# A change to a kernel

A Trainium2 kernel in raw Bass. Each change is traced through the code before it is run; then its result is given, and at the end why.

## The inputs

The reference program's inputs, by name, type and shape:

~~~text
r_dense_features: float32 [2048, 128]
ids: int32 [2048, 26]
tbl_0: float32 [1250, 128]
tbl_1: float32 [1250, 128]
tbl_2: float32 [12500, 128]
tbl_3: float32 [12500, 128]
tbl_4: float32 [12500, 128]
tbl_5: float32 [12500, 128]
tbl_6: float32 [1250, 128]
tbl_7: float32 [1250, 128]
tbl_8: float32 [1000, 128]
tbl_9: float32 [1000, 128]
tbl_10: float32 [1000, 128]
tbl_11: float32 [125000, 128]
tbl_12: float32 [1250, 128]
tbl_13: float32 [1000, 128]
tbl_14: float32 [1250, 128]
tbl_15: float32 [1250, 128]
tbl_16: float32 [12500, 128]
tbl_17: float32 [12500, 128]
tbl_18: float32 [1250, 128]
tbl_19: float32 [1000, 128]
tbl_20: float32 [12500, 128]
tbl_21: float32 [1000, 128]
tbl_22: float32 [12500, 128]
tbl_23: float32 [1250, 128]
tbl_24: float32 [1250, 128]
tbl_25: float32 [1250, 128]
W_top1: float32 [607, 512]
b_top1: float32 [512]
W_top2: float32 [512, 256]
b_top2: float32 [256]
W_top3: float32 [256, 1]
~~~

## The kernel

This version passes the check below.

~~~python
import numpy as np
import concourse.bass as bass
from concourse import mybir
from contextlib import ExitStack
F32 = mybir.dt.float32
F32R = mybir.dt.float32r
I32 = mybir.dt.int32
ACT = mybir.ActivationFunctionType
ALU = mybir.AluOpType
BATCH, DIM, TABLES = 2048, 128, 26
FEATURES = TABLES + 1
HID1, HID2 = 512, 256
PAIRS = FEATURES * (FEATURES - 1) // 2
P = 128
TILE, CHUNK_TILES = P, 2
TILES = BATCH // TILE
CHUNK = TILE * CHUNK_TILES
CHUNKS = BATCH // CHUNK
MEMBERS = 4
GROUPS = TILE // MEMBERS
CHUNK_GROUPS = GROUPS * CHUNK_TILES
GROUP_COLS = MEMBERS * FEATURES
BATCH_GROUPS = 4
GRAM_BATCHES = GROUPS // BATCH_GROUPS
TURNS = [([8, 9], 8), ([10, 13], 8), ([19, 21], 8), ([0, 1], 10)]
PICKED = [f for of_turn, _ in TURNS for f in of_turn]
PARTS_OF = {f: parts for of_turn, parts in TURNS for f in of_turn}
GATHERED = [f for f in range(TABLES) if f not in PICKED]
NT = len(TURNS)
PICK_ITEMS = [(turn, part) for turn, (_, parts) in enumerate(TURNS) for part in range(parts)]
PICKS = len(PICK_ITEMS)
PICK_END = [sum(parts for _, parts in TURNS[:turn + 1]) for turn in range(NT)]
PART_KINDS = sorted(set(PARTS_OF.values()))
PART_AT = {f: sum(PARTS_OF[g] for g in PICKED[:n]) for n, f in enumerate(PICKED)}
ALL_PARTS = sum(PARTS_OF[f] for f in PICKED)
RING = 4
ID_SLOTS = 6
UNIT_SIZES = [4, 4, 4, 3, 3]
NU = len(UNIT_SIZES)
UNIT_END = [sum(UNIT_SIZES[:u + 1]) for u in range(NU)]
UNITS = [GATHERED[UNIT_END[u] - UNIT_SIZES[u]:UNIT_END[u]] for u in range(NU)]
ROW_SLOTS = 5
PLACE = {f: 1 + n for n, f in enumerate(GATHERED + PICKED)}
EMB_SLOTS = 3
SHIFTS = (FEATURES - 1) // 2
PAIR_TILES = 3
PAIR_F = FEATURES // PAIR_TILES
PAIR_ROWS = SHIFTS * PAIR_F
WRAP_F = FEATURES - SHIFTS
H1_TILES, H2_TILES = HID1 // P, HID2 // P
ACCS = H1_TILES + H2_TILES + 1
LAST_K = [PAIR_TILES] * H1_TILES + [H1_TILES - 1] * H2_TILES + [H2_TILES - 1]
MLP_ITEMS = [(acc, k) for acc in range(ACCS) for k in range(LAST_K[acc] + 1)]
SPANS = [(c * CHUNK, CHUNK) for c in range(CHUNKS - 1)] + [((TILES - 2 + j) * TILE, TILE) for j in range(2)]
LAST_Q = len(SPANS) - 2
SCRATCH_DMAS = 2 * MEMBERS
ODD_PICKS, SECOND_PICKS = 5, 20
L1_ITEMS = [(acc, k) for acc, k in MLP_ITEMS if acc < H1_TILES]
L2_ITEMS = [(acc, k) for acc, k in MLP_ITEMS if H1_TILES <= acc < ACCS - 1]
L3_ITEMS = [(acc, k) for acc, k in MLP_ITEMS if acc == ACCS - 1]
def merge(*lists):
    keyed = [((n + 0.5) / len(x), i, v) for i, x in enumerate(lists) for n, v in enumerate(x)]
    return [v for _, _, v in sorted(keyed, key=lambda k: k[:2])]
def turn_tables(turn):
    n0 = PICKED.index(TURNS[turn][0][0])
    return range(n0, n0 + len(TURNS[turn][0]))
def columns(event):
    kind, which = event[0], event[1:]
    if kind == "pairs":
        return 0
    if kind == "gram":
        return 4 * BATCH_GROUPS * GROUP_COLS
    if kind == "pick":
        return 2 * len(TURNS[PICK_ITEMS[which[1]][0]][0]) * CHUNK
    q, (acc, k) = which
    return (3 if acc < H1_TILES and k > 0 else 4) * SPANS[q][1]
def layers(q):
    return [[("mlp", q, m) for m in of_layer] for of_layer in (L1_ITEMS, L2_ITEMS, L3_ITEMS)]
def filler(t):
    gram = [("gram", t - 1, b) for b in range(GRAM_BATCHES)]
    if t % 2 == 0:
        first = ODD_PICKS if t > 2 else SECOND_PICKS
        picks = [("pick", t // 2, n) for n in range(first, PICKS)]
        return picks[:2] + gram + picks[2:]
    c = (t + 1) // 2
    first = ODD_PICKS if t > 1 else SECOND_PICKS
    picks = [("pick", c, n) for n in range(first)] if c < CHUNKS else []
    if t == 1:
        return picks[:2] + gram + picks[2:]
    q = (t - 3) // 2
    one, two, three = layers(q)
    split = [("pairs", q, k) for k in range(PAIR_TILES)]
    return picks[:1] + split + gram + one + picks[1:3] + two + picks[3:] + three
def schedule():
    out = [("table", n) for n in turn_tables(0)]
    for u in range(NU):
        out.append(("unit", 0, u))
        if u < NT:
            picks = [("pick", 0, n) for n in range(PICK_END[u - 1] if u else 0, PICK_END[u])]
            tables = [("table", n) for n in turn_tables(u + 1)] if u + 1 < NT else []
            out += picks[:2] + tables + picks[2:]
    out.append(("weights",))
    for t in range(1, TILES):
        items = filler(t)
        total = sum(columns(x) for x in items)
        done, u = 0, 0
        for x in items:
            out.append(x)
            done += columns(x)
            while u < NU - 1 and done * UNIT_END[-1] >= total * UNIT_END[u]:
                out.append(("unit", t, u))
                u += 1
        out += [("unit", t, v) for v in range(u, NU)]
    out += [("gram", TILES - 1, b) for b in range(GRAM_BATCHES)] + [("write",)]
    for q in range(LAST_Q, LAST_Q + 2):
        out += [("pairs", q, k) for k in range(PAIR_TILES)] + sum(layers(q), [])
    return out
def one_hots_at(event):
    if event[0] != "pick":
        return []
    i = PICKS * event[1] + event[2] + RING
    return [i] if i < PICKS * CHUNKS else []
def build(nc, gathered_ids, picked_ids, x_t, x_p, tables, w_pairs, w_dense_a, w_dense_b, b1, w2, b2, w3, eye, row_of, out):
    ids_t = gathered_ids.rearrange("(t p) f -> p t f", p=P)
    picked_ids_c = picked_ids.rearrange("n (c m) -> c n m", m=CHUNK)
    events = schedule()
    scratch = nc.dram_tensor("gram_scratch", [2, FEATURES + SHIFTS, FEATURES, MEMBERS, CHUNK_GROUPS], F32).ap()
    last_scratch = nc.dram_tensor("last_scratch", [2, FEATURES + SHIFTS, FEATURES, MEMBERS, GROUPS], F32).ap()
    with ExitStack() as ctx:
        def sb(name, shape, dt=F32):
            return ctx.enter_context(nc.sbuf_tensor(name, shape, dt))
        def pb(name):
            return ctx.enter_context(nc.psum_tensor(name, [P, 512], F32))
        def sem(name):
            return ctx.enter_context(nc.semaphore(name))
        index = sb("index", [P, TILES, len(GATHERED)], I32)
        rows = sb("rows", [P, ROW_SLOTS, 4, DIM])
        x_tile = sb("x_tile", [P, 2, TILE])
        emb = sb("emb", [P, EMB_SLOTS, GROUPS, FEATURES, MEMBERS])
        halves = sb("halves", [P, 2, ALL_PARTS * DIM], F32R)
        row_sb = sb("row_sb", [P, len(PART_KINDS), max(PART_KINDS)])
        ids_sb = sb("ids_sb", [P, ID_SLOTS, 2 * CHUNK], I32)
        one_hot = sb("one_hot", [P, RING, 2 * CHUNK], F32R)
        gram = sb("gram", [P, MEMBERS, FEATURES, CHUNK_GROUPS])
        raw_pairs = sb("raw_pairs", [PAIR_ROWS, PAIR_TILES, CHUNK])
        pairs = sb("pairs", [PAIR_ROWS, 2, PAIR_TILES, CHUNK], F32R)
        wp = sb("wp", [PAIR_ROWS, 2, PAIR_TILES, HID1], F32R)
        x_mlp = sb("x_mlp", [P, CHUNK])
        wx_sb = sb("wx_sb", [P, HID1])
        w2_sb = sb("w2_sb", [P, H1_TILES, HID2])
        w3_sb = sb("w3_sb", [P, H2_TILES])
        b1_sb = sb("b1_sb", [P, H1_TILES])
        b2_sb = sb("b2_sb", [P, H2_TILES])
        eye_sb = sb("eye_sb", [P, P])
        hidden = sb("hidden", [P, H1_TILES + H2_TILES, CHUNK])
        h1, h2 = hidden[:, 0:H1_TILES], hidden[:, H1_TILES:]
        y_row = h1[0:1, 0, :]
        gram_flat = gram[:].rearrange("r s g q -> r (s g q)")
        tile_cols = MEMBERS * FEATURES * GROUPS
        last_gram = [gram_flat[:, j * tile_cols:(j + 1) * tile_cols].rearrange(
            "r (s g q) -> r s g q", s=MEMBERS, g=FEATURES) for j in range(2)]
        spare = emb[:, EMB_SLOTS - 1].rearrange("d q f s -> d (q f s)")
        raw_tables = []
        for f in PICKED:
            home, first = (spare, TURNS[NT - 1][0][0]) if f in TURNS[NT - 1][0] else (gram_flat, PICKED[0])
            at = (PART_AT[f] - PART_AT[first]) * DIM
            raw_tables.append(home[:, at:at + PARTS_OF[f] * DIM])
        raw_wp = hidden[0:PAIR_ROWS].rearrange("r m n -> r (m n)").rearrange("r (k n) -> r k n", k=PAIR_TILES)
        wxb_at = PART_AT[TURNS[NT - 1][0][0]] * DIM
        wxb_sb = gram_flat[:, wxb_at:wxb_at + HID1]
        unit_ps = [pb(f"unit_ps{i}") for i in range(2)]
        gram_ps = [pb(f"gram_ps{i}") for i in range(2)]
        mlp_ps = [pb(f"mlp_ps{i}") for i in range(2)]
        turn_ps = [pb(f"turn_ps{i}") for i in range(2)]
        index_in = [sem(f"index_in{i}") for i in range(2)]
        ids_in = [sem(f"ids_in{i}") for i in range(ID_SLOTS)]
        table_in = [sem(f"table_in{n}") for n in range(len(PICKED))]
        high_split, low_split = sem("high_split"), sem("low_split")
        row_in, eye_in, wp_in, weights_in = sem("row_in"), sem("eye_in"), sem("wp_in"), sem("weights_in")
        wp_high, wp_split, dense_summed = sem("wp_high"), sem("wp_split"), sem("dense_summed")
        x_in, x_placed = [sem(f"x_in{i}") for i in range(2)], sem("x_placed")
        gathered = [sem(f"gathered{i}") for i in range(ROW_SLOTS)]
        unit_ready, unit_taken = sem("unit_ready"), sem("unit_taken")
        one_hot_ready, one_hot_used, turn_taken = sem("one_hot_ready"), sem("one_hot_used"), sem("turn_taken")
        gram_ready, gram_taken = sem("gram_ready"), sem("gram_taken")
        scratch_out, last_out = sem("scratch_out"), sem("last_out")
        x_mlp_in, pairs_in = sem("x_mlp_in"), [sem(f"pairs_in{k}") for k in range(PAIR_TILES)]
        pairs_high, pairs_split = sem("pairs_high"), sem("pairs_split")
        mlp_ready, mlp_taken, y_out = sem("mlp_ready"), sem("mlp_taken"), sem("y_out")
        WEIGHT_DMAS = 6
        def table_half(half, n):
            at = PART_AT[PICKED[n]] * DIM
            return halves[:, half, at:at + PARTS_OF[PICKED[n]] * DIM]
        def emb_place(t, place, n):
            return emb[:, t % EMB_SLOTS, :, place:place + n, :].rearrange("d q f s -> d f q s")
        def landed(n):
            return 16 * sum(UNIT_SIZES[m % NU] for m in range(n % ROW_SLOTS, n + 1, ROW_SLOTS))
        def write_members(engine, own, to, members, written):
            for s in members:
                engine.dma_start(to[0:FEATURES, :, s], own[s:GROUP_COLS:MEMBERS, s]).then_inc(written, 16)
                engine.dma_start(to[FEATURES:, WRAP_F:, s],
                                 own[s:MEMBERS * SHIFTS:MEMBERS, s, WRAP_F:]).then_inc(written, 16)
        block = ctx.enter_context(nc.Block())
        @block.sync
        def _(sp):
            def load_ids(c, turn):
                n = NT * c + turn
                if n >= ID_SLOTS:
                    before, of = divmod(n - ID_SLOTS, NT)
                    sp.wait_ge(one_hot_ready, PICKS * before + PICK_END[of])
                n0, n1 = turn_tables(turn)[0], turn_tables(turn)[-1] + 1
                sp.dma_start(ids_sb[:, n % ID_SLOTS, :].rearrange("p (a m) -> p a m", m=CHUNK),
                             picked_ids_c[c][n0:n1].unsqueeze(0).broadcast_to([P, n1 - n0, CHUNK])
                             ).then_inc(ids_in[n % ID_SLOTS], 16)
            def load_table(n):
                f = PICKED[n]
                sp.dma_start(raw_tables[n], tables[f].rearrange("(p r) d -> p (r d)", r=PARTS_OF[f])
                             ).then_inc(table_in[n], 16)
            def load_x(t):
                if t >= 2:
                    sp.wait_ge(x_placed, t - 1)
                sp.dma_start(x_tile[:, t % 2, :], x_t[:, t * TILE:(t + 1) * TILE]).then_inc(x_in[t % 2], 16)
            def read_pairs(of, groups, col):
                n = MEMBERS * groups
                row = FEATURES * n
                for k in range(PAIR_TILES):
                    first = of[1 + PAIR_F * k, PAIR_F * k, 0, :]
                    src = bass.AP(tensor=first.tensor, offset=first.offset,
                                  ap=[[row, SHIFTS], [row + n, PAIR_F], [1, n]])
                    sp.dma_start(raw_pairs[:, k, col:col + n], src
                                 ).then_inc(pairs_in[k], 16)
            def bounce(c):
                sp.wait_ge(gram_taken, GRAM_BATCHES * CHUNK_TILES * (c + 1))
                write_members(sp, gram, scratch[c % 2], range(MEMBERS), scratch_out)
                if c:
                    sp.wait_ge(mlp_ready, ACCS * (c - 1) + H1_TILES)
                sp.dma_start(x_mlp[:, :], x_p[:, c * CHUNK:(c + 1) * CHUNK]).then_inc(x_mlp_in, 16)
                sp.wait_ge(scratch_out, 16 * SCRATCH_DMAS * (c + 1))
                read_pairs(scratch[c % 2], CHUNK_GROUPS, 0)
            def bounce_tile(j):
                sp.wait_ge(gram_taken, GRAM_BATCHES * (TILES - 1 + j))
                write_members(sp, last_gram[j], last_scratch[j], range(2) if j else range(MEMBERS),
                              last_out if j else scratch_out)
                if j == 0:
                    sp.wait_ge(mlp_ready, ACCS * (LAST_Q - 1) + H1_TILES)
                    sp.dma_start(x_mlp[:, :], x_p[:, (CHUNKS - 1) * CHUNK:]).then_inc(x_mlp_in, 16)
                if j == 0:
                    sp.wait_ge(scratch_out, 16 * SCRATCH_DMAS * CHUNKS)
                else:
                    sp.wait_ge(last_out, 16 * SCRATCH_DMAS)
                    for k in range(PAIR_TILES):
                        sp.wait_ge(pairs_in[k], 16 * CHUNKS)
                read_pairs(last_scratch[j], GROUPS, j * TILE)
            def store(q):
                at, n = SPANS[q]
                sp.wait_ge(mlp_taken, ACCS * (q + 1))
                sp.dma_start(out[0:1, at:at + n], y_row[:, 0:n]).then_inc(y_out, 16)
            sp.dma_start(index[:, 0, :], ids_t[:, 0, :]).then_inc(index_in[0], 16)
            for turn in range(NT):
                for n in turn_tables(turn):
                    load_table(n)
                load_ids(0, turn)
                if turn == 0:
                    sp.dma_start(index[:, 1:, :], ids_t[:, 1:, :]).then_inc(index_in[1], 16)
            for t in range(2):
                load_x(t)
            sp.dma_start(raw_wp, w_pairs).then_inc(wp_in, 16)
            for n in range(NT, ID_SLOTS):
                load_ids(*divmod(n, NT))
            for dst, src in ((wx_sb[:], w_dense_a), (wxb_sb, w_dense_b), (w2_sb[:], w2), (w3_sb[:], w3),
                             (b1_sb[:], b1), (b2_sb[:], b2)):
                sp.dma_start(dst, src).then_inc(weights_in, 16)
            for t in range(1, TILES):
                if t + 1 < TILES:
                    load_x(t + 1)
                if t % 2:
                    if t < TILES - 1:
                        load_ids((t + 1) // 2, NT - 2)
                        load_ids((t + 1) // 2, NT - 1)
                    if t == TILES - 1:
                        bounce_tile(0)
                        store(LAST_Q - 1)
                else:
                    bounce(t // 2 - 1)
                    if t >= 4:
                        store(t // 2 - 2)
                    if t // 2 + 1 < CHUNKS:
                        load_ids(t // 2 + 1, 0)
                        load_ids(t // 2 + 1, 1)
            bounce_tile(1)
            store(LAST_Q)
            store(LAST_Q + 1)
            sp.wait_ge(y_out, 16 * len(SPANS))
        @block.gpsimd
        def _(pool):
            for t in range(TILES):
                if t < 2:
                    pool.wait_ge(index_in[t], 16)
                for u, unit in enumerate(UNITS):
                    n = NU * t + u
                    if n >= ROW_SLOTS:
                        pool.wait_ge(unit_ready, n - ROW_SLOTS + 1)
                    for a, f in enumerate(unit):
                        nc.gpsimd.indirect_dma_start(
                            out=rows[:, n % ROW_SLOTS, a, :], out_offset=None, in_=tables[f],
                            in_offset=bass.IndirectOffsetOnAxis(ap=index[:, t, PLACE[f] - 1:PLACE[f]], axis=0),
                        ).then_inc(gathered[n % ROW_SLOTS], 16)
        @block.tensor
        def _(pe):
            def unit(t, u):
                n = NU * t + u
                pe.wait_ge(gathered[n % ROW_SLOTS], landed(n))
                if n >= 2:
                    pe.wait_ge(unit_taken, n - 1)
                for a in range(UNIT_SIZES[u]):
                    last = nc.tensor.transpose(unit_ps[n % 2][:, a * TILE:(a + 1) * TILE],
                                               rows[:, n % ROW_SLOTS, a, :], eye_sb[:, :])
                last.then_inc(unit_ready, 1)
            def gram_batch(t, b):
                if b == 0:
                    pe.wait_ge(unit_taken, NU * (t + 1))
                    pe.wait_ge(x_placed, t + 1)
                    pe.wait_ge(turn_taken, NT * (t // CHUNK_TILES + 1))
                n = GRAM_BATCHES * t + b
                if n >= 2:
                    pe.wait_ge(gram_taken, n - 1)
                for a in range(BATCH_GROUPS):
                    q = b * BATCH_GROUPS + a
                    group = emb[:, t % EMB_SLOTS, q].rearrange("d f s -> d (f s)")
                    last = nc.tensor.matmul(gram_ps[n % 2][0:GROUP_COLS, a * GROUP_COLS:(a + 1) * GROUP_COLS],
                                            group, group, start=True, stop=True)
                last.then_inc(gram_ready, 1)
            def pick(c, n):
                turn, part = PICK_ITEMS[n]
                of_turn, parts = TURNS[turn]
                if part == 0:
                    if c == 0:
                        pe.wait_ge(low_split, turn_tables(turn)[-1] + 1)
                    if NT * c + turn >= 2:
                        pe.wait_ge(turn_taken, NT * c + turn - 1)
                pe.wait_ge(one_hot_ready, PICKS * c + n + 1)
                for a, f in enumerate(of_turn):
                    at = (PART_AT[f] + part) * DIM
                    for half in range(2):
                        last = nc.tensor.matmul(
                            turn_ps[(NT * c + turn) % 2][:, a * CHUNK:(a + 1) * CHUNK], halves[:, half, at:at + DIM],
                            one_hot[:, (PICKS * c + n) % RING, a * CHUNK:(a + 1) * CHUNK],
                            start=(part == 0 and a == 0 and half == 0),
                            stop=(part == parts - 1 and a == len(of_turn) - 1 and half == 1),
                            skip_group_check=True)
                last.then_inc(one_hot_used, 1)
            def products(q, acc, k):
                at, n = SPANS[q]
                col = TILE if q == LAST_Q + 1 else 0
                if acc < H1_TILES:
                    m = slice(acc * P, (acc + 1) * P)
                    if k == 0:
                        return [(wx_sb[:, m], x_mlp[:, col:col + n])]
                    high, low = pairs[:, 0, k - 1, col:col + n], pairs[:, 1, k - 1, col:col + n]
                    return [(wp[:, 0, k - 1, m], high), (wp[:, 0, k - 1, m], low), (wp[:, 1, k - 1, m], high)]
                if acc < H1_TILES + H2_TILES:
                    m = acc - H1_TILES
                    return [(w2_sb[:, k, m * P:(m + 1) * P], h1[:, k, 0:n])]
                return [(w3_sb[:, k:k + 1], h2[:, k, 0:n])]
            def mlp_item(q, acc, k):
                done = ACCS * q
                if acc == 0 and k == 0:
                    pe.wait_ge(x_mlp_in, 16 * (min(q, LAST_Q) + 1))
                    if q == 0:
                        pe.wait_ge(weights_in, 16 * WEIGHT_DMAS)
                        pe.wait_ge(dense_summed, 1)
                        pe.wait_ge(wp_split, 1)
                if acc == 0 and k > 0:
                    pe.wait_ge(pairs_split, PAIR_TILES * q + k)
                if k == 0 and done + acc >= 2:
                    pe.wait_ge(mlp_taken, done + (acc if acc in (H1_TILES, ACCS - 1) else acc - 1))
                n = SPANS[q][1]
                o = mlp_ps[(done + acc) % 2][0:(1 if acc == ACCS - 1 else P), 0:n]
                pieces = products(q, acc, k)
                for i, (lhs, rhs) in enumerate(pieces):
                    last = nc.tensor.matmul(o, lhs, rhs, start=(k == 0 and i == 0),
                                            stop=(k == LAST_K[acc] and i == len(pieces) - 1))
                if k == LAST_K[acc]:
                    last.then_inc(mlp_ready, 1)
            pe.wait_ge(eye_in, 16)
            for kind, *which in events:
                if kind == "unit":
                    unit(*which)
                elif kind == "gram":
                    gram_batch(*which)
                elif kind == "pick":
                    pick(*which)
                elif kind == "mlp":
                    mlp_item(which[0], *which[1])
        @block.scalar
        def _(act):
            def take_unit(t, u):
                n, size = NU * t + u, UNIT_SIZES[u]
                if u == 0:
                    if t == EMB_SLOTS - 1:
                        act.wait_ge(low_split, len(PICKED))
                    if t >= EMB_SLOTS:
                        act.wait_ge(gram_ready, GRAM_BATCHES * (t - EMB_SLOTS + 1))
                act.wait_ge(unit_ready, n + 1)
                nc.scalar.copy(emb_place(t, PLACE[UNITS[u][0]], size),
                               unit_ps[n % 2][:, 0:size * TILE].rearrange("d (f q s) -> d f q s", f=size, s=MEMBERS)
                               ).then_inc(unit_taken, 1)
                if u == NU - 1:
                    act.wait_ge(x_in[t % 2], 16 * (t // 2 + 1))
                    nc.scalar.copy(emb_place(t, 0, 1)[:, 0],
                                   x_tile[:, t % 2, :].rearrange("d (q s) -> d q s", s=MEMBERS)).then_inc(x_placed, 1)
            def take_batch(t, b):
                n = GRAM_BATCHES * t + b
                act.wait_ge(gram_ready, n + 1)
                last = t >= TILES - CHUNK_TILES
                if b == 0 and t % CHUNK_TILES == 0 and t:
                    act.wait_ge(scratch_out, 16 * SCRATCH_DMAS * (t // CHUNK_TILES))
                if n == 0:
                    act.wait_ge(low_split, turn_tables(NT - 1)[0])
                    act.wait_ge(dense_summed, 1)
                to = last_gram[t % CHUNK_TILES] if last else gram
                q0 = b * BATCH_GROUPS + (0 if last else t % CHUNK_TILES * GROUPS)
                nc.scalar.copy(to[0:GROUP_COLS, :, :, q0:q0 + BATCH_GROUPS],
                               gram_ps[n % 2][0:GROUP_COLS, 0:BATCH_GROUPS * GROUP_COLS].rearrange(
                                   "r (q g s) -> r s g q", q=BATCH_GROUPS, s=MEMBERS)).then_inc(gram_taken, 1)
            def take_turn(c, turn):
                size, place = len(TURNS[turn][0]), PLACE[TURNS[turn][0][0]]
                act.wait_ge(one_hot_used, PICKS * c + PICK_END[turn])
                if c == 1 and turn == 0:
                    act.wait_ge(low_split, len(PICKED))
                if c and turn == 0:
                    act.wait_ge(gram_ready, GRAM_BATCHES * (CHUNK_TILES * c + 2 - EMB_SLOTS))
                src = turn_ps[(NT * c + turn) % 2][:, 0:size * CHUNK].rearrange(
                    "d (f j q s) -> d f j q s", f=size, j=CHUNK_TILES, s=MEMBERS)
                for j in range(CHUNK_TILES):
                    last = nc.scalar.copy(emb_place(CHUNK_TILES * c + j, place, size), src[:, :, j])
                last.then_inc(turn_taken, 1)
            def take_acc(q, acc):
                act.wait_ge(mlp_ready, ACCS * q + acc + 1)
                n = SPANS[q][1]
                src = mlp_ps[(ACCS * q + acc) % 2]
                if acc == 0 and q:
                    act.wait_ge(y_out, 16 * q)
                if acc == 0 and q == 0:
                    act.wait_ge(wp_split, 1)
                if acc < H1_TILES:
                    nc.scalar.activation(h1[:, acc, 0:n], src[:, 0:n], ACT.Relu,
                                         bias=b1_sb[:, acc:acc + 1]).then_inc(mlp_taken, 1)
                elif acc < ACCS - 1:
                    m = acc - H1_TILES
                    nc.scalar.activation(h2[:, m, 0:n], src[:, 0:n], ACT.Relu,
                                         bias=b2_sb[:, m:m + 1]).then_inc(mlp_taken, 1)
                else:
                    nc.scalar.copy(y_row[:, 0:n], src[0:1, 0:n]).then_inc(mlp_taken, 1)
            act.dma_start(row_sb[:], row_of).then_inc(row_in, 16)
            act.dma_start(eye_sb[:, :], eye).then_inc(eye_in, 16)
            def cast_table(n):
                act.wait_ge(table_in[n], 16)
                nc.scalar.copy(table_half(0, n), raw_tables[n]).then_inc(high_split, 1)
            for kind, *which in events:
                if kind == "table":
                    cast_table(*which)
                elif kind == "unit":
                    take_unit(*which)
                elif kind == "gram":
                    take_batch(*which)
                elif kind == "pick" and which[1] + 1 in PICK_END:
                    take_turn(which[0], PICK_END.index(which[1] + 1))
                elif kind == "mlp" and which[1][1] == LAST_K[which[1][0]]:
                    take_acc(which[0], which[1][0])
                elif kind == "write":
                    act.wait_ge(gram_taken, GRAM_BATCHES * TILES)
                    write_members(act, last_gram[1], last_scratch[1], range(2, MEMBERS), last_out)
        @block.vector
        def _(dve):
            def build_one_hot(i):
                c, n = divmod(i, PICKS)
                turn, part = PICK_ITEMS[n]
                of_turn, parts = TURNS[turn]
                slot = (NT * c + turn) % ID_SLOTS
                if part == 0:
                    dve.wait_ge(ids_in[slot], 16 * ((NT * c + turn) // ID_SLOTS + 1))
                if i >= RING:
                    dve.wait_ge(one_hot_used, i + 1 - RING)
                size = len(of_turn) * CHUNK
                kind = PART_KINDS.index(parts)
                nc.vector.tensor_scalar(one_hot[:, i % RING, 0:size], ids_sb[:, slot, 0:size],
                                        row_sb[:, kind, part:part + 1], None, ALU.is_equal).then_inc(one_hot_ready, 1)
            def split_table(n):
                dve.wait_ge(high_split, n + 1)
                nc.vector.tensor_tensor(table_half(1, n), raw_tables[n],
                                        table_half(0, n).bitcast(F32), ALU.subtract).then_inc(low_split, 1)
            def split_weights():
                dve.wait_ge(weights_in, 16 * WEIGHT_DMAS)
                nc.vector.tensor_tensor(wx_sb[:, :], wx_sb[:, :], wxb_sb, ALU.add).then_inc(dense_summed, 1)
                dve.wait_ge(wp_in, 16)
                nc.vector.tensor_copy(wp[:, 0], raw_wp).then_inc(wp_high, 1)
                dve.wait_ge(wp_high, 1)
                nc.vector.tensor_tensor(wp[:, 1], raw_wp, wp[:, 0].bitcast(F32),
                                        ALU.subtract).then_inc(wp_split, 1)
            def split_pairs(q, k):
                n = SPANS[q][1]
                col = TILE if q == LAST_Q + 1 else 0
                whole, high = raw_pairs[:, k, col:col + n], pairs[:, 0, k, col:col + n]
                dve.wait_ge(pairs_in[k], 16 * (q + 1))
                nc.vector.tensor_copy(high, whole).then_inc(pairs_high, 1)
                dve.wait_ge(pairs_high, PAIR_TILES * q + k + 1)
                nc.vector.tensor_tensor(pairs[:, 1, k, col:col + n], whole, high.bitcast(F32),
                                        ALU.subtract).then_inc(pairs_split, 1)
            dve.wait_ge(row_in, 16)
            for i in range(RING):
                build_one_hot(i)
            for event in events:
                for i in one_hots_at(event):
                    build_one_hot(i)
                if event[0] == "table":
                    split_table(event[1])
                elif event[0] == "weights":
                    split_weights()
                elif event[0] == "pairs":
                    split_pairs(*event[1:])
def pair_rows():
    feature_at = [0] + [1 + f for f in GATHERED + PICKED]
    index = {}
    for i in range(FEATURES):
        for j in range(i + 1, FEATURES):
            index[i, j] = len(index)
    found = np.zeros((PAIR_ROWS, PAIR_TILES), np.int64)
    for k in range(PAIR_TILES):
        for d in range(SHIFTS):
            for n in range(PAIR_F):
                f = PAIR_F * k + n
                a, b = feature_at[f], feature_at[(f + d + 1) % FEATURES]
                found[d * PAIR_F + n, k] = index[min(a, b), max(a, b)]
    return found
def sample_order():
    order = []
    for at, n in SPANS:
        order += [at + MEMBERS * q + s for s in range(MEMBERS) for q in range(n // MEMBERS)]
    return np.array(order)
def kernel(**inputs):
    import concourse.bacc as bacc
    from concourse.bass_utils import run_bass_kernel_spmd
    a = {k: np.ascontiguousarray(v) for k, v in inputs.items()}
    w1 = a["W_top1"]
    order = sample_order()
    row_of = np.zeros((P, len(PART_KINDS), max(PART_KINDS)), np.float32)
    for kind, parts in enumerate(PART_KINDS):
        row_of[:, kind, :parts] = np.arange(P * parts).reshape(P, parts)
    arrays = {
        "gathered_ids": np.ascontiguousarray(a["ids"][:, GATHERED]),
        "picked_ids": np.ascontiguousarray(a["ids"][:, PICKED].T),
        "x_t": np.ascontiguousarray(a["r_dense_features"].T),
        "x_p": np.ascontiguousarray(a["r_dense_features"][order].T),
        "w_pairs": np.ascontiguousarray(w1[DIM:DIM + PAIRS][pair_rows()]),
        "w_dense_a": np.ascontiguousarray(w1[:DIM]),
        "w_dense_b": np.ascontiguousarray(w1[DIM + PAIRS:]),
        "b1": np.ascontiguousarray(a["b_top1"].reshape(H1_TILES, P).T),
        "w2": np.ascontiguousarray(a["W_top2"].reshape(H1_TILES, P, HID2).transpose(1, 0, 2)),
        "b2": np.ascontiguousarray(a["b_top2"].reshape(H2_TILES, P).T),
        "w3": np.ascontiguousarray(a["W_top3"].reshape(H2_TILES, P).T),
        "eye": np.eye(P, dtype=np.float32),
        "row_of": row_of,
    }
    for f in range(TABLES):
        table = a[f"tbl_{f}"]
        if f in PICKED:
            blank = np.zeros((P * PARTS_OF[f] - table.shape[0], DIM), np.float32)
            table = np.concatenate([table, blank])
        arrays[f"tbl_{f}"] = table
    nc = bacc.Bacc("TRN2", target_bir_lowering=False, num_devices=1)
    ap = {k: nc.dram_tensor(k, v.shape, mybir.dt.from_np(v.dtype), kind="ExternalInput").ap()
          for k, v in arrays.items()}
    out = nc.dram_tensor("y", (1, BATCH), F32, kind="ExternalOutput").ap()
    build(nc, ap["gathered_ids"], ap["picked_ids"], ap["x_t"], ap["x_p"], [ap[f"tbl_{f}"] for f in range(TABLES)],
          ap["w_pairs"], ap["w_dense_a"], ap["w_dense_b"], ap["b1"], ap["w2"], ap["b2"], ap["w3"], ap["eye"],
          ap["row_of"], out)
    r = run_bass_kernel_spmd(nc, [arrays], core_ids=[0])
    y = np.asarray(r.results[0]["y"]).reshape(BATCH)
    return y[np.argsort(order)].reshape(BATCH, 1)
~~~

## The check

Each version is built for the chip and then run in the instruction-level simulator with its race detector on. The run must end, and the outputs must be finite and agree with the reference within bounds. A version can fail by a data race, a semaphore race, a deadlock, NaN or inf, wrong values, a read of memory that it has not written, or a refusal by the build. The simulator fills memory that was never written with NaN and refuses most reads of bytes that still belong to an earlier tile.

## Change 1, to the kernel above

~~~diff
--- before.py
+++ after.py
@@ -54,7 +54,7 @@
 SPANS = [(c * CHUNK, CHUNK) for c in range(CHUNKS - 1)] + [((TILES - 2 + j) * TILE, TILE) for j in range(2)]
 LAST_Q = len(SPANS) - 2
 SCRATCH_DMAS = 2 * MEMBERS
-ODD_PICKS, SECOND_PICKS = 5, 20
+ODD_PICKS, SECOND_PICKS = 12, 20
 L1_ITEMS = [(acc, k) for acc, k in MLP_ITEMS if acc < H1_TILES]
 L2_ITEMS = [(acc, k) for acc, k in MLP_ITEMS if H1_TILES <= acc < ACCS - 1]
 L3_ITEMS = [(acc, k) for acc, k in MLP_ITEMS if acc == ACCS - 1]
@@ -138,7 +138,7 @@
         x_tile = sb("x_tile", [P, 2, TILE])
         emb = sb("emb", [P, EMB_SLOTS, GROUPS, FEATURES, MEMBERS])
         halves = sb("halves", [P, 2, ALL_PARTS * DIM], F32R)
-        row_sb = sb("row_sb", [P, len(PART_KINDS), max(PART_KINDS)])
+        row_sb = sb("row_sb", [P, len(PART_KINDS) * max(PART_KINDS)])
         ids_sb = sb("ids_sb", [P, ID_SLOTS, 2 * CHUNK], I32)
         one_hot = sb("one_hot", [P, RING, 2 * CHUNK], F32R)
         gram = sb("gram", [P, MEMBERS, FEATURES, CHUNK_GROUPS])
@@ -171,12 +171,13 @@
         unit_ps = [pb(f"unit_ps{i}") for i in range(2)]
         gram_ps = [pb(f"gram_ps{i}") for i in range(2)]
         mlp_ps = [pb(f"mlp_ps{i}") for i in range(2)]
+        row_ps = gram_ps[1][:, BATCH_GROUPS * GROUP_COLS:BATCH_GROUPS * GROUP_COLS + len(PART_KINDS) * max(PART_KINDS)]
         turn_ps = [pb(f"turn_ps{i}") for i in range(2)]
         index_in = [sem(f"index_in{i}") for i in range(2)]
         ids_in = [sem(f"ids_in{i}") for i in range(ID_SLOTS)]
         table_in = [sem(f"table_in{n}") for n in range(len(PICKED))]
         high_split, low_split = sem("high_split"), sem("low_split")
-        row_in, eye_in, wp_in, weights_in = sem("row_in"), sem("eye_in"), sem("wp_in"), sem("weights_in")
+        row_in, row_placed, eye_in, wp_in, weights_in = sem("row_in"), sem("row_placed"), sem("eye_in"), sem("wp_in"), sem("weights_in")
         wp_high, wp_split, dense_summed = sem("wp_high"), sem("wp_split"), sem("dense_summed")
         x_in, x_placed = [sem(f"x_in{i}") for i in range(2)], sem("x_placed")
         gathered = [sem(f"gathered{i}") for i in range(ROW_SLOTS)]
@@ -281,12 +282,12 @@
                         bounce_tile(0)
                         store(LAST_Q - 1)
                 else:
+                    if t // 2 + 1 < CHUNKS:
+                        load_ids(t // 2 + 1, 0)
+                        load_ids(t // 2 + 1, 1)
                     bounce(t // 2 - 1)
                     if t >= 4:
                         store(t // 2 - 2)
-                    if t // 2 + 1 < CHUNKS:
-                        load_ids(t // 2 + 1, 0)
-                        load_ids(t // 2 + 1, 1)
             bounce_tile(1)
             store(LAST_Q)
             store(LAST_Q + 1)
@@ -452,7 +453,7 @@
                                          bias=b2_sb[:, m:m + 1]).then_inc(mlp_taken, 1)
                 else:
                     nc.scalar.copy(y_row[:, 0:n], src[0:1, 0:n]).then_inc(mlp_taken, 1)
-            act.dma_start(row_sb[:], row_of).then_inc(row_in, 16)
+            act.dma_start(row_sb[:], row_of.rearrange("p k n -> p (k n)")).then_inc(row_in, 16)
             act.dma_start(eye_sb[:, :], eye).then_inc(eye_in, 16)
             def cast_table(n):
                 act.wait_ge(table_in[n], 16)
@@ -483,9 +484,10 @@
                 if i >= RING:
                     dve.wait_ge(one_hot_used, i + 1 - RING)
                 size = len(of_turn) * CHUNK
-                kind = PART_KINDS.index(parts)
-                nc.vector.tensor_scalar(one_hot[:, i % RING, 0:size], ids_sb[:, slot, 0:size],
-                                        row_sb[:, kind, part:part + 1], None, ALU.is_equal).then_inc(one_hot_ready, 1)
+                at = PART_KINDS.index(parts) * max(PART_KINDS) + part
+                nc.vector.tensor_tensor(one_hot[:, i % RING, 0:size], ids_sb[:, slot, 0:size],
+                                        row_ps[:, at:at + 1].broadcast_to([P, size]),
+                                        ALU.is_equal).then_inc(one_hot_ready, 1)
             def split_table(n):
                 dve.wait_ge(high_split, n + 1)
                 nc.vector.tensor_tensor(table_half(1, n), raw_tables[n],
@@ -508,6 +510,8 @@
                 nc.vector.tensor_tensor(pairs[:, 1, k, col:col + n], whole, high.bitcast(F32),
                                         ALU.subtract).then_inc(pairs_split, 1)
             dve.wait_ge(row_in, 16)
+            nc.vector.tensor_copy(row_ps, row_sb[:, :]).then_inc(row_placed, 1)
+            dve.wait_ge(row_placed, 1)
             for i in range(RING):
                 build_one_hot(i)
             for event in events:
~~~

### Trace

1. The hunks, in the diff's order.
- `ODD_PICKS` 5 → 12: moves pick events between odd and even fillers; touches `one_hot`, `ids_sb`, `turn_ps`.
- `row_sb` becomes `[P, 2*10]`, flat, same 80 bytes per partition.
- New `row_ps`: a view of `gram_ps[1]`, columns 432 to 451.
- New semaphore `row_placed`.
- In `sp`, for even t, two `load_ids` calls move ahead of `bounce`.
- The DMA source of `row_sb` is rearranged to match.
- `build_one_hot` becomes a `tensor_tensor` whose second input is `row_ps[:, at:at + 1].broadcast_to([P, size])`.
- The vector prologue gains a `tensor_copy` into `row_ps` and a wait.

2. `ODD_PICKS`. `PICK_END` is [8, 16, 24, 34], and `PICKS` is 34. For odd t from 3 to 13 the filler carries picks 0 to 11, and for even t > 2 picks 12 to 33; t = 1 and t = 2 keep 20. Every pick still occurs once, in order. Can the earlier turn 0 completion deadlock? `take_turn(c, 0)` waits for `GRAM_BATCHES * (CHUNK_TILES * c + 2 - EMB_SLOTS)`, which is 8(2c−1). For c = 2 that is 24, the grams of tiles 0 to 2. Tile 2's gram is in filler 3, and the order there is `picks[:1] + split + gram + one + picks[1:3] + two + picks[3:] + three`, so all eight batches precede pick 7. The same holds at c = 7, filler 13: 104 batches reach tile 12. PE pick 8 waits for `turn_taken` 4c, the turn before the previous one, already taken by then. This closes.

3. One-hot lookahead. Pick n builds one-hot n + 4. Pick 11 builds 15, the last of turn 1, so an odd filler needs only the ids of turns 0 and 1, issued at the preceding even t. The next even filler starts at pick 12, which builds 16, from turn 2; those ids were requested at odd t = 2c − 1. Their wait is for turn 0 of chunk c − 1, long built. Closed.

4. Moved `load_ids`. At even t with c = t/2 + 1, turn 0 gives n = 4c, and `divmod(4c − 6, 4)` gives chunk c − 2, turn 2, so the wait is 34(c−2) + 24. Turn 1 waits 34(c−1). At t = 2 these are 24 and 34, both in chunk 0; at t = 12, c = 7, they are 194 and 204. Could these depend on the `bounce` now behind them? One-hots of chunk t/2 − 1 are released by picks in fillers t − 3 and t − 2. The MLP work in filler t − 3 has q = t/2 − 3, whose bounce was issued at t − 4. No cycle forms. Slot reuse still waits for the completed readers through `one_hot_ready`. Closed.

5. Operand legality and initialisation. `4 * 108 = 432`, and 432 + 20 = 452 ≤ 512, so `row_ps` stays inside its 2 KiB bank. The copy writes fp32, a 4-byte dtype. The new `tensor_tensor` has one PSUM input and one SBUF input; the Trainium skill's PSUM page allows at most one tensor input from PSUM. `row_sb` lands before `dve.wait_ge(row_in, 16)`, and the copy's completion is awaited by `row_placed` ≥ 1, which covers the same-engine read after write. Kinds are [8, 10]; `at` is part for kind 0 and 10 + part for kind 1, matching the flattened array. All reached columns are written first.

6. Does a gram matmul destroy the row numbers? The matmul writes `a * GROUP_COLS:(a + 1) * GROUP_COLS`, at most columns 0 to 431. With `start=True` it clears the bank's written-bits; the PSUM page says that the data stays and remains readable by VectorE. The values therefore survive as bytes.

7. Who else uses that bank at the same time? `gram_ps[n % 2]` with n = 8t + b puts every odd batch in `gram_ps[1]`: PE writes partitions 0 to 107, and ACT reads them in `take_batch`. `build_one_hot` now reads all 128 partitions of the same bank on the vector engine, for every one-hot until index 271. Chunk 0 is mostly built before any gram, but the later chunks overlap. In filler t = 1 the events begin pick(1,0), pick(1,1), then gram batches 0 to 7, with units interleaved. After pick(1,1) increments `one_hot_used` to 36, DVE can build i = 34 + 1 + 4 = 39, whose wait is `i + 1 − RING` = 36.

8. Is that read ordered against gram batch 1? `gram_batch` waits on `unit_taken`, `x_placed`, `turn_taken` and, from n ≥ 2, `gram_taken`. None counts a one-hot. The next PE wait that includes one-hot 39 is pick(1,5), `one_hot_ready` ≥ 40, which comes after the grams, since the t = 1 order is `picks[:2] + gram + picks[2:]`. On the DVE side the only waits are `ids_in` and `one_hot_used`; neither follows a gram. So the DVE read of columns 432 to 451 and the PE write of columns 0 to 431 in `gram_ps[1]` are unordered in both directions. The column sets are disjoint, but the PSUM page says that a different address in the same bank and quadrant still collides, with an error and wrong reads.

9. ACT against DVE. `take_batch` of batch 1 waits only for `gram_ready` there, plus the one-time waits at n = 0. It reads the same bank as one-hots 39 and later, again unordered; the page lists ScalarE read with VectorE read as a collision too. The pattern recurs at a middle trip, t = 7: pick(4,0) lets one-hot 140 be built while the grams of tile 6 run. It ends with chunk 7's picks in filler 14.

10. The reordering and the schedule change close, and the new operands are legal and initialised. What remains is a bank shared by PE, ACT and DVE with no semaphore joining them, first reachable in filler 1. The forecast is a PSUM bank conflict reported as a race, ahead of any wrong value that it would cause on the chip. The residual chance of passing is that the detector compares only bytes, which are disjoint.

Verdict before the run: it fails with a data race (chance of passing: 10 in 100).

### Result

The version failed with a data race.

~~~text
PsumBankConflict: PSUM bank conflict (core 0): PE WRITE(gram_ps1) and the earlier DVE READ(gram_ps1) both use PSUM bank 3, partitions 0-31, and nothing orders them: the earlier instruction is DVE instruction #47 and engine PE is only synchronized with DVE instructions through #45.
Prior Instruction I-5161 : DVE TensorTensor wait:S[one_hot_used]>=34 out=[dt.float32r@one_hot_set+512:[[2048, 128], [1, 512]]] in=[dt.int32@ids_sb_set+2048:[[3072, 128], [1, 512]], dt.float32@gram_ps1_set+435:[[512, 128], [0, 512]]] op=AluOpType.is_equal  update:S[one_hot_ready]++1
Current Instruction I-1473 :  PE Matmult out=[dt.float32@gram_ps1_set:[[512, 108], [1, 108]]] in=[dt.float32@emb_set+432:[[10368, 128], [1, 108]], dt.float32@emb_set+432:[[10368, 128], [1, 108]]] start_tensor_calc=True stop_tensor_calc=True tile_size=(128, 128) tile_position=(0, 0) 
~~~

## Trying a fix

Step 8 found this: `I-1473` is gram batch 1 of tile 0, and the read at `gram_ps1_set+435` with `one_hot_used` >= 34 is one-hot 37. All eight banks are allotted, so the repair drops `row_ps` and reads the landed, flat `row_sb` directly.

~~~diff
--- before.py
+++ after.py
@@ -172,5 +172,4 @@
         gram_ps = [pb(f"gram_ps{i}") for i in range(2)]
         mlp_ps = [pb(f"mlp_ps{i}") for i in range(2)]
-        row_ps = gram_ps[1][:, BATCH_GROUPS * GROUP_COLS:BATCH_GROUPS * GROUP_COLS + len(PART_KINDS) * max(PART_KINDS)]
         turn_ps = [pb(f"turn_ps{i}") for i in range(2)]
         index_in = [sem(f"index_in{i}") for i in range(2)]
@@ -178,5 +177,5 @@
         table_in = [sem(f"table_in{n}") for n in range(len(PICKED))]
         high_split, low_split = sem("high_split"), sem("low_split")
-        row_in, row_placed, eye_in, wp_in, weights_in = sem("row_in"), sem("row_placed"), sem("eye_in"), sem("wp_in"), sem("weights_in")
+        row_in, eye_in, wp_in, weights_in = sem("row_in"), sem("eye_in"), sem("wp_in"), sem("weights_in")
         wp_high, wp_split, dense_summed = sem("wp_high"), sem("wp_split"), sem("dense_summed")
         x_in, x_placed = [sem(f"x_in{i}") for i in range(2)], sem("x_placed")
@@ -487,5 +486,5 @@
                 at = PART_KINDS.index(parts) * max(PART_KINDS) + part
                 nc.vector.tensor_tensor(one_hot[:, i % RING, 0:size], ids_sb[:, slot, 0:size],
-                                        row_ps[:, at:at + 1].broadcast_to([P, size]),
+                                        row_sb[:, at:at + 1].broadcast_to([P, size]),
                                         ALU.is_equal).then_inc(one_hot_ready, 1)
             def split_table(n):
@@ -511,6 +510,4 @@
                                         ALU.subtract).then_inc(pairs_split, 1)
             dve.wait_ge(row_in, 16)
-            nc.vector.tensor_copy(row_ps, row_sb[:, :]).then_inc(row_placed, 1)
-            dve.wait_ge(row_placed, 1)
             for i in range(RING):
                 build_one_hot(i)
~~~

No vector instruction touches PSUM any more, so DVE can meet neither PE nor ACT in a bank. `row_in` >= 16 covers every read of `row_sb`, which nothing rewrites. Both SBUF inputs start at partition 0, and no space is added. The `ODD_PICKS` schedule and the moved `load_ids` ran only up to the first grams; recounting their waits shows no cycle, but a later fault there is the remaining risk. Chance of passing: 90 in 100.

The patched version passed the check.

The pass confirms that `row_sb` can feed the same `tensor_tensor`, and that the rest of the change completes with it; no hunk was tested alone, and the patched version was not run on a chip. The failed run had reached neither part that the try says ran up to the first grams: `ODD_PICKS` first matters in filler 3, and the moved `load_ids` stand behind `load_x(3)`, which waits for tile 1's `x_placed`. The patch cures the fault and adds no wait. It gives up the PSUM placement of the row numbers, with its copy and `row_placed`. Waits joining one-hots with the odd gram batches, on PE and ACT alike, would be another place to mend.

## Why change 1 failed

The deciding rule stands in the message and in the Trainium skill's PSUM page: disjoint columns of one bank and quadrant still collide. By that page an actual overlap on the chip raises `PSUM_COLLISION` and mostly corrupts the read; not run. Before the change the part numbers came from `row_sb` in SBUF, and no vector instruction touched PSUM, so gram batches and one-hots needed no wait between them.

The trace in hindsight. The forecast was right. Steps 7 and 8 decided it: the shared bank, then the missing wait between a one-hot and gram batch 1. Their example, one-hot 39, is equally unordered; the message names an earlier one, already beyond what `pick(1,1)` covers.

Step 3's "an odd filler needs only the ids of turns 0 and 1" is false for t = 1. That filler carries picks 0 to 19, which build one-hots up to 23 of chunk 1, so it also needs the ids of turn 2. They are requested at t = 1 behind a wait for `one_hot_ready` >= 8, so the step's conclusion stands.

Step 7's "mostly" is too weak: `pick(0,33)` waits for all 34 one-hots of chunk 0, so the whole chunk is built before any gram.

Step 9 goes too far with "one-hots 39 and later" for batch 1. One-hot 40 waits for `pick(1,2)`, which PE issues after gram batch 3, and that batch waits until ACT has taken batch 1. One-hot 39 has no such wait, so the step's hazard is real.

The result settles step 10's doubt whether the detector compares only bytes: it compares bank and partitions. Step 9's ACT and DVE pair was not reported; the patched version lacks it, since the one-hots no longer read PSUM.

To carry over. When a constant is parked in unused columns of a PSUM bank, check that every access by another engine to that bank and quadrant is ordered, directly or through other waits, against the constant's write and each of its reads, because disjoint columns do not separate them.
